# A change to a kernel

A Trainium2 kernel in raw Bass. Each change is traced through the code before it is run; then its result is given, and at the end why.

## The inputs

The reference program's inputs, by name, type and shape:

~~~text
x: float32 [2, 512, 1024]
ctx_4096: float32 [2, 1024, 1024]
g_xattn: float32 [2]
g_ffn: float32 [2]
L0_xattn_x1_scale: float32 [1]
L0_xattn_x1_zp: float32 [1]
L0_xattn_x2_scale: float32 [1]
L0_xattn_x2_zp: float32 [1]
L0_ffn_W_org: float32 [1024, 1024]
L0_ffn_lora_down: float32 [8, 1024, 64]
L0_ffn_lora_up: float32 [8, 64, 1024]
L0_ffn_lora_keys: float32 [8, 128]
L0_ffn_Wq: float32 [128, 1024]
L1_xattn_Wq: float32 [1024, 1024]
L1_xattn_Wk: float32 [1024, 256]
L1_xattn_Wv: float32 [1024, 256]
L1_xattn_Wo: float32 [1024, 1024]
L1_ffn_gate_w: float32 [1025, 3]
L1_ffn_gate_b: float32 [3]
L1_ffn_w1: float32 [3, 1024, 1024]
L1_ffn_b1: float32 [3, 1024]
L1_ffn_w2: float32 [3, 1024, 1024]
L1_ffn_b2: float32 [3, 1024]
~~~

## The kernel

This version passes the check below. Parts that the changes do not touch are left out, as marked.

~~~python
from contextlib import ExitStack
import numpy as np
import concourse.bass as bass
from concourse import mybir
F32 = mybir.dt.float32
BF16 = mybir.dt.bfloat16
I32 = mybir.dt.int32
ALU = mybir.AluOpType
ACT = mybir.ActivationFunctionType
AX = mybir.AxisListType
P = 128
B, S, D = 2, 512, 1024
SC = 1024
KT = D // P
TT = B * S // P
TB = S // P
HALF = 512
E_LORA, R_LORA, K_LORA = 8, 64, 128
ER = E_LORA * R_LORA
JT = ER // P
HEADS, KV_HEADS, HD = 32, 8, 32
REP = HEADS // KV_HEADS
KVD = KV_HEADS * HD
GROUPS = B * KV_HEADS
STEPS = REP * SC // P
EXPERTS, TOPK = 3, 2
SLOTS = B * TOPK
# ... lines 28 to 30 left out
QMAX = 255.0
EPS = 1e-5
WT_LAYOUT = [("kv", 4), ("down", 4), ("org", 8), ("up", 4), ("q", 8), ("o", 8)]
N_WT = sum(n for _, n in WT_LAYOUT)
WT_AT = {name: sum(n for _, n in WT_LAYOUT[:i]) for i, (name, _) in enumerate(WT_LAYOUT)}
# ... lines 36 to 44 stand in the diff
H_BANK = (7, 6, 7, 6, 1, 6, 7, 2)
LQ_BANK = (6, 0)
Q_BANKS = (6, 7, 2, 3)
Q_S = 4
Q_EARLY = 2
Q_TURN = 14
Q_KEYS = 3
# ... lines 52 to 59 left out
def scores_in(item):
    n, count = B * KT - Q_S, STEPS + LEAD
# ... lines 62 to 76 left out
def build(nc, x, ctx_nat, ctx_t, wts, lora_q, lora_keys, scalars, gate_w, w1, b1, w2, b2, out):
    with ExitStack() as ctx:
        def sb(name, shape, dt):
            return ctx.enter_context(nc.sbuf_tensor(name, shape, dt))
        def sem(name):
            return ctx.enter_context(nc.semaphore(name))
        X = sb("X", [P, TT * D], F32)
# ... lines 84 to 86 left out
        V = sb("V", [P, B * KT * KVD], F32)
# ... lines 88 to 90 left out
        xn = [sb(f"xn{i}", [P, D], F32) for i in range(2)]
# ... lines 92 to 95 left out
        zero = sb("zero", [P, 1], F32)
        sc = sb("sc", [P, N_SC], F32)
        rs1 = sb("rs1", [P, 1], F32)
        rs2 = sb("rs2", [P, 1], F32)
        tg = sb("tg", [P, 4], F32)
# ... lines 101 to 107 stand in the diff
        rowq = sb("rowq", [P, TT], F32)
        lq = sb("lq", [P, B], F32)
        keys = sb("keys", [P, E_LORA], F32)
        coef = sb("coef", [1, 4, B * E_LORA], F32)
        coefs = sb("coefs", [1, B, 3], F32)
        cvec = sb("cvec", [P, B * JT], F32)
# ... lines 114 to 117 left out
        gwf = sb("gwf", [P, KT * EXPERTS], F32)
        gwh = sb("gwh", [P, KT * EXPERTS], BF16)
        gwl = sb("gwl", [P, KT * EXPERTS], BF16)
        b1t = sb("b1t", [P, EXPERTS * KT], F32)
        rowabs = sb("rowabs", [P, TT], F32)
        AM = sb("AM", [P, B, 2, TB], F32)
        AS = sb("AS", [P, B, 2], F32)
        rt = sb("rt", [P, B, 4], F32)
        rb = sb("rb", [P, B, EXPERTS], F32)
# ... lines 127 to 130 left out
        rk = sb("rk", [1, B, 7], F32)
        idxf = sb("idxf", [1, B, TOPK], F32)
        idx = sb("idx", [1, B * TOPK], I32)
# ... lines 134 to 140 left out
        kb = [[R[1][:, b * half_r + i * 2 * SC:b * half_r + (i + 1) * 2 * SC] for i in range(2)] for b in range(B)]
        junk_q = R[1][:, half_r:half_r + D]
        CB = R[1][:, 0:half_r].bitcast(F32).rearrange("p (b n) -> p b n", b=B)
# ... lines 144 to 158 left out
        rec, onat = xn[1][:, 0:S], xn[1][:, S:]
        w1_h, w1_l, w2_h, w2_l = R[0], R[1], R[2], R[3]
        hid = R[5][:, :].bitcast(F32)
        b2b = xn[0]
        junk = V[:, 0:D // 2].bitcast(BF16)
        stage_e = stage_w + stage_c
        bank = [ctx.enter_context(nc.psum_tensor(f"bank{i}", [P, HALF], F32)) for i in range(8)]
# ... lines 166 to 171 stand in the diff
        x_in = [sem(f"x_in{i}") for i in range(TT)]
        lqw_in = sem("lqw_in")
        w_first = sem("w_first")
        kv_first = sem("kv_first")
        wt_hi = sem("wt_hi")
# ... lines 177 to 179 left out
        qc_step = sem("qc_step")
        tg_done = sem("tg_done")
        c_act = sem("c_act")
        c_clip = sem("c_clip")
        c_done = sem("c_done")
# ... lines 185 to 190 stand in the diff
        xq_turned = sem("xq_turned")
        xq_t = sem("xq_t")
        kv_step = sem("kv_step")
        rowq_done = sem("rowq_done")
        ln_bias = sem("ln_bias")
# ... lines 196 to 269 left out
        def o_cols(g):
            b, kv = divmod(g, KV_HEADS)
            return slice(kv * D + b * S, kv * D + (b + 1) * S)
# ... lines 273 to 279 left out
        def _(sp):
            def load_weights(first, count):
                for n in range(first, first + count):
                    if n >= 2:
                        sp.wait_ge(wt_done, n - 1)
                    sp.dma_start(stage_w[n % 2][:, :], wts[n]).then_inc(w_in[n % 2], 16)
            def load_context(count):
                for _ in range(count):
                    n = loaded[0]
                    loaded[0] += 1
                    if n >= RING:
                        sp.wait_ge(c_done, n - RING + 1)
                    kind, b, k = CHUNKS[n]
                    sp.dma_start(ring[n % RING], (ctx_t if kind == "T" else ctx_nat)[b, k]).then_inc(c_in[n % RING], 16)
            def load_x(t):
                sp.dma_start(X[:, t * D:(t + 1) * D], x[t]).then_inc(x_in[t], 16)
            loaded = [0]
# ... lines 297 to 317 stand in the diff
                sp.wait_ge(k_lo, 4 * (b + 1))
                for part, src in enumerate(kb[b]):
                    sp.dma_start(k_scr[b, part].rearrange("(c p) s -> p c s", c=2),
                                 src.rearrange("p (c s) -> p c s", c=2)).then_inc(k_out, 16)
            load_context(RING)
            keys_out(0)
            load_context(len(CHUNKS) - loaded[0])
            load_weights(WT_AT["down"], 2)
            sp.wait_ge(c_done, len(CHUNKS))
            sp.dma_start(LQW[:, :], lora_q).then_inc(lqw_in, 16)
            keys_out(1)
            load_weights(WT_AT["down"] + 2, 2)
            load_weights(WT_AT["org"], 8)
            load_weights(WT_AT["up"], 4)
            load_weights(WT_AT["q"], 8)
            def queries_out(b, c):
                sp.wait_ge(q_lo, KT * b + c + 1)
                for part, src in enumerate((qb_h, qb_l)):
                    sp.dma_start(q_scr[c, bass.ds(b, 1), part].rearrange("o p s -> (o p) s"),
                                 src[:, (c % 4) * S:(c % 4 + 1) * S]).then_inc(q_out[c % 4], 16)
            def keys_in(g):
                b, kv = divmod(g, KV_HEADS)
                for row, part in ((0, 0), (32, 1), (64, 0)):
                    sp.dma_start(KS[g % 3][row:row + HD, :],
                                 k_scr[b, part, ds(kv, HD), :]).then_inc(qk_in[g % 3], 16)
            def queries_in(g):
                b, kv = divmod(g, KV_HEADS)
                for row, part in ((0, 0), (32, 0), (64, 1)):
                    sp.dma_start(QS[g % 3][row:row + HD, :].rearrange("p (h s) -> p h s", h=REP),
                                 q_scr[kv, b, part].rearrange("(h d) s -> d h s", h=REP)).then_inc(qk_in[g % 3], 16)
            def rows_in(g):
                sp.wait_ge(row_lo, g + 1)
                for row, src in ((96, row_h), (97, row_l)):
                    sp.dma_start(QS[g % 3][row:row + 1, :].rearrange("o (r n) -> o r n", r=ROWS),
                                 src[:, :]).then_inc(row_in, 16)
            sp.wait_ge(k_out, 16 * 2 * B)
            sp.wait_ge(nat_mm, 2 * TT)
            for g in range(Q_KEYS):
                keys_in(g)
            for item in range(B * KT):
                b, c = divmod(item, KT)
# ... lines 359 to 361 left out
                if c % 2 == 1:
                    load_weights(WT_AT["o"] + item // 2, 1)
                if item < Q_KEYS:
                    sp.wait_ge(q_out[c], 16 * 2)
                    queries_in(item)
            for slot in range(4):
                sp.wait_ge(q_out[slot], 16 * 2 * B * KT // 4)
            for g in range(1, GROUPS):
                rows_in(g)
                if g + 2 < GROUPS:
                    sp.wait_ge(st_mm, STEPS * g)
                    queries_in(g + 2)
                    keys_in(g + 2)
            reg = sp.alloc_register("expert_sp")
            def expert(s):
                sp.wait_ge(idx_done, s // TOPK + 1)
                sp.reg_load(reg, idx[0:1, s:s + 1])
                return sp.snap(reg, min_val=0, max_val=EXPERTS - 1)
            def load_expert(n, w, e, first, last):
                for c in range(first, last):
                    if n + c - N_WT >= RING_E:
                        sp.wait_ge(wt_done, n + c - RING_E + 1)
                    sp.dma_start(stage_e[(n + c - N_WT) % RING_E][:, :],
                                 w[bass.ds(e, 1), c].rearrange("o p n -> (o p) n")).then_inc(expert_in(n + c)[0], 16)
            sp.wait_ge(wt_done, N_WT)
            sp.wait_ge(o_lo, GROUPS)
            sp.wait_ge(st_mm, STEPS * GROUPS)
            e = expert(0)
            load_expert(W1_N(0), w1, e, 0, KT)
            for s in range(SLOTS):
                load_expert(W1_N(s) + KT, w2, e, 0, RING_E)
                if s == 0:
                    sp.wait_ge(turned, 3 * TT - 1)
                else:
                    sp.wait_ge(eo_done, 2 * TB * s)
                sp.dma_start(b2b[:, :], b2[bass.ds(e, 1), :].to_broadcast([P, D])).then_inc(b2_in, 16)
# ... lines 398 to 401 left out
            sp.wait_ge(x_out, 32 * TT)
        @block.gpsimd
        def _(pool):
# ... lines 405 to 410 left out
            def split(n, stage, hi, lo):
                pool.wait_ge(w_in[stage], 16 * ((n - stage) // 2 + 1) if isinstance(n, int) else 8 * n - 8 * stage + 16)
                pool.tensor_tensor(hi, stage_w[stage][:, :], zero[:, :].to_broadcast([P, D]), ALU.add).then_inc(wt_hi, 1)
                pool.wait_ge(wt_hi, n + 1)
                pool.tensor_tensor(lo, stage_w[stage][:, :], hi, ALU.subtract).then_inc(wt_done, 1)
            def split_group(name, hi, lo):
                first, count = WT_AT[name], dict(WT_LAYOUT)[name]
                with pool.Fori(0, count // 2) as i:
                    for j in range(2):
                        at_col = bass.ds(i * (2 * D) + j * D, D)
                        split(first + 2 * i + j, j, hi[:, at_col], lo[:, at_col])
            for i in range(2):
                half = ds(i, HALF)
                pool.wait_ge((w_first, w_in[0])[i], 16)
                pool.tensor_tensor(kv_h[:, half], stage_w[0][:, half], zero[:, :].to_broadcast([P, HALF]),
                                   ALU.add).then_inc((kv_first, wt_hi)[i], 1)
# ... lines 427 to 430 left out
                pool.tensor_tensor(kv_l[:, half], stage_w[0][:, half], kv_h[:, half],
                                   ALU.subtract).then_inc((kv_first, wt_done)[i], 1)
            for n in range(1, 4):
                split(n, n % 2, kv_h[:, ds(n, D)], kv_l[:, ds(n, D)])
            pool.wait_ge(kv_step, B * KT)
            def add_columns(b):
                pool.wait_ge(cb_done, 2 * (b + 1))
                for t in range(b * TB, (b + 1) * TB):
                    pool.wait_ge(x_row, t + 1)
                    xt = X[:, t * D:(t + 1) * D]
                    pool.tensor_tensor(xt, xt, CB[:, b, :], ALU.add).then_inc(x_pre, 1)
            def split_down(i):
                split(WT_AT["down"] + i, i % 2, down_h[:, ds(i, D)], down_l[:, ds(i, D)])
# ... lines 444 to 448 left out
            pool.tensor_tensor(lqw_h, LQW[:, :], zero[:, :].to_broadcast([P, KT * P]), ALU.add).then_inc(lqw_hi, 1)
            pool.wait_ge(lqw_hi, 1)
            pool.tensor_tensor(lqw_l, LQW[:, :], lqw_h, ALU.subtract).then_inc(lqw_done, 1)
# ... lines 452 to 457 left out
            pool.wait_ge(h_mm, B * JT)
            split_group("q", q_h, q_l)
            pool.wait_ge(nat_mm, 2 * TT)
            def stage_values(g):
                if g >= 2:
                    pool.wait_ge(pv_mm, KT * (g - 1))
                b, kv = divmod(g, KV_HEADS)
                src = V[:, b * KT * KVD:(b + 1) * KT * KVD].rearrange("p (t n) -> p t n", t=KT)
                pool.tensor_copy(VS[g % 2].rearrange("p (t n) -> p t n", t=KT), src[:, :, ds(kv, HD)]).then_inc(vs_done, 1)
# ... lines 467 to 469 left out
            def divide(g):
# ... lines 471 to 473 left out
                pool.tensor_tensor(onat, o_raw[g % 2], rec, ALU.mult).then_inc(o_mul, 1)
            def divided_lo(g):
                cols = o_cols(g)
                pool.wait_ge(o_hi, g + 1)
                pool.tensor_tensor(XTl[:, cols], onat, XTh[:, cols], ALU.subtract).then_inc(o_lo, 1)
            for slot in range(4):
                pool.wait_ge(q_out[slot], 16 * 2 * B * KT // 4)
            for g in range(GROUPS):
                for j in range(KT // 2):
# ... lines 483 to 489 left out
                    pool.tensor_tensor(PS[(0, 1, 2, 1)[j]], PB[2 * j % 4], PB[2 * j % 4 + 1], ALU.add).then_inc(p_add, 1)
                    if j % 2 == 1:
                        pool.wait_ge(p_add, 4 * g + j + 1)
                        pool.dma_start(PS[j - 1], PS[1], accum_op=ALU.add).then_inc(ps_sum[j // 2], 16)
# ... lines 494 to 502 left out
            for n in range(N_WT, N_WT + 2 * KT * SLOTS):
# ... lines 504 to 509 left out
                pool.tensor_tensor(lo[:, cols], stage_e[(n - N_WT) % RING_E][:, :], hi[:, cols],
                                   ALU.subtract).then_inc(wt_done, 1)
        @block.tensor
        def _(pe):
            pe.wait_ge(madeb, 2)
            def triple(outs, ah, al, bh, bl, first, last):
                for a, bs in ((ah, bh), (ah, bl), (al, bh)):
                    for o, m in zip(outs, bs):
                        mm = pe.matmul(o, a, m, start=first and a is ah and bs is bh,
                                       stop=last and a is al)
                return mm
            def kv_tile(k, first, again, begin=False):
# ... lines 522 to 525 left out
                for m in range(2):
                    if again:
                        pe.wait_ge(k_lo, 2 * (m + 1))
                    for a, r in ((kv_h, ct_h), (kv_h, ct_l), (kv_l, ct_h)):
# ... lines 530 to 537 left out
                        for h in range(2):
                            mm = pe.matmul(bank[2 * m + h][:, :], w(a, m * P, P), c(r, h * HALF, HALF),
                                           start=first and a is kv_h and r is ct_h, stop=False, skip_group_check=True)
                for t in range(KT):
                    if again and t % 2 == 0:
                        pe.wait_ge((v_act, v_dve)[t // 4], t // 2 % 2 + 1)
                    for a, r in ((ct_h, kv_h), (ct_h, kv_l), (ct_l, kv_h)):
                        mm = pe.matmul(bank[4 + t // 2][:, (t % 2) * KVD:(t % 2 + 1) * KVD], c(a, t * P, P),
                                       w(r, KVD, KVD), start=first and t % 2 == 0 and a is ct_h and r is kv_h,
                                       stop=False, skip_group_check=True)
                return mm
            def keys_values(b):
                for k in range(KT):
                    begin = b == 0 and k == 0
                    if not begin:
                        if b == 0:
                            pe.wait_ge(wt_done, k // 2 + 1)
                        pe.wait_ge(c_done, CHUNKS.index(("T", b, k)) + 1)
# ... lines 556 to 569 left out
                    pe.wait_ge(xq_t, t - 1)
                for k in range(KT):
                    mm = pe.transpose(bank_b[6 + t % 2][:, k * P:(k + 1) * P], XQ[:, t * D + k * P:t * D + (k + 1) * P],
                                      identb[:, :])
                mm.then_inc(xq_turned, 1)
# ... lines 575 to 581 stand in the diff
                                      identf[:, :])
                mm.then_inc(turned, 1)
            def quantised_tile(t):
                pe.wait_ge(xq_t, t + 1)
                if t >= 2:
# ... lines 587 to 608 left out
            def lora_hidden(u):
                b, j = divmod(u, JT)
# ... lines 611 to 616 left out
            pe.wait_ge(c_done, CHUNKS.index(("N", 0, KT - 1)) + 1)
# ... lines 618 to 630 left out
            pe.wait_ge(c_done, len(CHUNKS))
# ... lines 632 to 646 left out
            pe.wait_ge(wt_done, WT_AT["org"])
# ... lines 648 to 666 left out
            def token_tile(m, t, par, w_h, w_l, lora):
# ... lines 668 to 675 left out
                if lora:
                    if isinstance(t, int) and t == 0:
                        pe.wait_ge(h_lo, B * JT)
# ... lines 679 to 697 left out
            def query_item(item, steps=()):
                b, c = divmod(item, KT)
# ... lines 700 to 711 left out
            def first_queries():
                pe.wait_ge(wt_done, WT_AT["o"])
# ... lines 714 to 718 left out
            pe.wait_ge(wt_done, WT_AT["q"])
            token_phase(TT, org_h, org_l, True, before_last=first_queries)
            pe.wait_ge(x_up, 4 * TT)
            def score_step(u):
                g, n = divmod(u, STEPS)
# ... lines 724 to 733 left out
            def over_keys(out_bank, weights, probs, first, last):
                for h in range(REP):
                    mm = pe.matmul(out_bank[h * HD:(h + 1) * HD, :], weights, probs[:, h * S:(h + 1) * S],
                                   start=first, stop=last)
# ... lines 738 to 753 left out
            def output_part(t, k, first, last):
# ... lines 755 to 758 left out
                for n in range(first, last):
# ... lines 760 to 777 left out
            def group(g):
                for t in range(STEPS):
                    kt, h = divmod(t, REP)
# ... lines 781 to 804 left out
            for item in range(Q_EARLY, B * KT):
# ... lines 806 to 810 left out
            pe.wait_ge(q_lo, B * KT)
# ... lines 812 to 816 left out
            def gate_logits(b):
                pe.wait_ge(t_lo, 2 * (2 * TT + TB * (b + 1)))
                pe.wait_ge(rt_read, b)
                for t in range(b * TB, (b + 1) * TB):
                    for k in range(KT):
                        cols = slice(k * D + t * P, k * D + (t + 1) * P)
                        e3 = slice(k * EXPERTS, (k + 1) * EXPERTS)
                        mm = triple([bank[6][:, t * EXPERTS:(t + 1) * EXPERTS]], XTh[:, cols], XTl[:, cols],
                                    [gwh[:, e3]], [gwl[:, e3]], k == 0, k == KT - 1)
# ... lines 826 to 862 left out
            def second_layer(s):
                for i in range(TB):
# ... lines 865 to 868 left out
                    else:
                        pe.wait_ge(rt_read, B)
# ... lines 871 to 897 left out
            second_layer(0)
            first_layer(1, 0)
            second_layer(1)
            with pe.Fori(TOPK, SLOTS) as s:
                first_layer(s, 1)
# ... lines 903 to 909 stand in the diff
                if kind == "T":
                    if b == 1:
                        act.wait_ge(kv_step, k + 1)
                    act.activation(ct_h[:, k * D:(k + 1) * D], ring[n % RING], ACT.Copy).then_inc(c_act, 1)
                else:
                    act.activation(ring[n % RING], ring[n % RING], ACT.Identity, bias=sc[:, SC_Z2:SC_Z2 + 1],
                                   scale=rs2[:, 0:1]).then_inc(c_act, 1)
            def root(n, par):
# ... lines 918 to 926 stand in the diff
                    act.wait_ge(rowq_done, t)
                act.activation(junk_q, XQ[:, t * D:(t + 1) * D], ACT.Copy, accum_out=rowq[:, t:t + 1]).then_inc(rowq_done, 1)
            def kv_out(b):
                act.wait_ge(kv_step, KT * (b + 1))
                for i in (0, 1, 2, 3, 4, 5) if b == 0 else (4, 5, 0, 1, 2, 3):
                    if i < 4:
                        act.activation(kb[b][0][:, i * HALF:(i + 1) * HALF], bank[i][:, :], ACT.Copy).then_inc(k_hi, 1)
                    else:
                        at_v = b * KT * KVD + (i - 4) * HALF
                        act.activation(V[:, at_v:at_v + HALF], bank[i][:, :], ACT.Copy).then_inc(v_act, 1)
            def add_rows(t):
                act.wait_ge(rterm_done, 1)
                act.activation(X[:, t * D:(t + 1) * D], X[:, t * D:(t + 1) * D], ACT.Identity,
                               bias=rterm[:, t:t + 1]).then_inc(x_row, 1)
            def quantised_out(t):
# ... lines 942 to 994 stand in the diff
                act.wait_ge(turned, n + 1)
                for i in range(2):
                    act.activation(xt_tile(XTh, t, i), bank[4 + i][:, :].rearrange("p (k n) -> p k n", k=4),
                                   ACT.Copy).then_inc(t_hi, 1)
# ... lines 999 to 1002 left out
            def scale_rows(t):
                root(TT + t, t % 2)
# ... lines 1005 to 1007 left out
                act.activation(xn[t % 2][:, :], X[:, t * D:(t + 1) * D], ACT.Identity, bias=lnv[t % 2][:, 6:7],
                               scale=lnv[t % 2][:, 5:6]).then_inc(xn_done, 1)
# ... lines 1010 to 1014 left out
            def lora_exp(b):
                act.wait_ge(co_step, 6 * b + 3)
                act.activation(coef[0:1, 1, ds(b, E_LORA)], coef[0:1, 2, ds(b, E_LORA)], ACT.Exp,
                               scale=float(K_LORA) ** -0.5 / S).then_inc(co_exp, 1)
            def hidden_out(u):
                b, j = divmod(u, JT)
                act.wait_ge(cv_done, 2 * (b + 1))
                act.wait_ge(h_mm, u + 1)
                act.activation(HT_h[:, j * D + b * S:j * D + (b + 1) * S], bank[H_BANK[u]][:, :], ACT.Copy,
# ... lines 1024 to 1029 stand in the diff
            for t in range(2, TT):
                turned_out(t - 2)
                scale_rows(t)
            lora_exp(0)
            turned_out(TT - 2)
# ... lines 1035 to 1040 left out
            for u in range(JT, B * JT):
# ... lines 1042 to 1061 left out
            def exp_group(g):
                for t in range(STEPS):
                    kt, h = divmod(t, REP)
# ... lines 1065 to 1068 left out
                    act.activation(PB[kt % 4][:, h * S:(h + 1) * S], bank[t_bank(g, t)][:, :], ACT.Exp,
                                   scale=float(HD) ** -0.5).then_inc(exp_done, 1)
# ... lines 1071 to 1079 left out
            for item in range(B * KT):
# ... lines 1081 to 1091 left out
            root(3 * TT, 0)
            sums_out(GROUPS - 1)
            act.wait_ge(vs_done, GROUPS)
            def weights_hi(first, count):
                for c in range(first, first + count):
# ... lines 1097 to 1110 left out
            for s in range(SLOTS):
# ... lines 1112 to 1114 left out
                for e, func in enumerate((ACT.Tanh, ACT.Gelu, ACT.Silu)):
                    with act.If_eq(reg, e):
                        for f in range(KT):
# ... lines 1118 to 1120 left out
                            act.activation(hid[:, f * S:(f + 1) * S], bank[f % 4][:, :], func,
                                           bias=b1t[:, e * KT + f:e * KT + f + 1]).then_inc(act_done, 1)
# ... lines 1123 to 1127 left out
                if s % TOPK == TOPK - 1:
                    for t in range(b * TB, (b + 1) * TB):
                        for h in range(2):
                            half = ds(h, HALF)
                            act.wait_ge(x_fin, 2 * (TB * s + t - b * TB) + h + 1)
                            act.dma_start(out[t][:, half], X[:, t * D + h * HALF:t * D + (h + 1) * HALF]).then_inc(x_out, 16)
        @block.vector
        def _(dve):
# ... lines 1136 to 1138 left out
            def chunk(n):
                kind, b, k = CHUNKS[n]
                cols = slice(k * D, (k + 1) * D)
                dve.wait_ge(c_act, n + 1)
                if kind == "T":
                    dve.tensor_tensor(ct_l[:, cols], ring[n % RING], ct_h[:, cols], ALU.subtract).then_inc(c_done, 1)
                else:
                    clip_round(ring[n % RING], Q2[b][:, cols], c_clip, b * KT + k, c_done)
            def carry_wait():
                dve.memset(carrier[:, :], 0.0)
            def statistics(n, xt, par, between=lambda: None):
                v = lnv[par]
                carry_wait()
                for h in range(2):
                    dve.bn_stats(stats[par][:, h, :], xt(h)).then_inc(ln_step, 1)
                    if h == 0:
                        between()
                dve.wait_ge(ln_step, 8 * n + 2)
                carry_wait()
                dve.bn_aggr(mv[par][:, :], stats[par][:, :, :]).then_inc(ln_step, 1)
                dve.wait_ge(ln_step, 8 * n + 3)
                dve.tensor_scalar(v[:, 0:1], mv[par][:, 1:2], EPS, None, ALU.add).then_inc(ln_step, 1)
            def root_inverse(n, par):
                v = lnv[par]
                dve.wait_ge(ln_sd, n + 1)
                dve.reciprocal(v[:, 2:3], v[:, 1:2]).then_inc(ln_step, 1)
                dve.wait_ge(ln_step, 8 * n + 5)
                dve.tensor_scalar(v[:, 3:4], v[:, 2:3], v[:, 2:3], v[:, 0:1], ALU.mult, ALU.mult).then_inc(ln_step, 1)
                dve.wait_ge(ln_step, 8 * n + 6)
                dve.tensor_scalar(v[:, 4:5], v[:, 3:4], -0.5, 1.5, ALU.mult, ALU.add).then_inc(ln_step, 1)
                dve.wait_ge(ln_step, 8 * n + 7)
                dve.tensor_scalar(v[:, 5:6], v[:, 4:5], v[:, 2:3], None, ALU.mult).then_inc(ln_step, 1)
                dve.wait_ge(ln_step, 8 * n + 8)
            def apply(n, xt, par, free):
                v = lnv[par]
                root_inverse(n, par)
                free()
                dve.tensor_scalar(xn[par][:, :], xt(None), mv[par][:, 0:1], v[:, 5:6], ALU.subtract,
                                  ALU.mult).then_inc(xn_done, 1)
            def clip_round(buf, dst, clip, n, done):
                dve.tensor_scalar(buf, buf, 0.0, QMAX, ALU.max, ALU.min).then_inc(clip, 1)
                dve.wait_ge(clip, n + 1)
                dve.tensor_scalar(dst, buf, MAGIC, MAGIC + MID, ALU.add, ALU.subtract).then_inc(done, 1)
            def normalise(n, xt, par, free):
                statistics(n, xt, par)
                apply(n, xt, par, free)
            def x_tile(t):
                return lambda h: X[:, t * D:(t + 1) * D] if h is None else X[:, t * D + h * HALF:t * D + (h + 1) * HALF]
            def quantise_x(t):
                dve.wait_ge(xq_sc, t + 1)
                clip_round(xn[t % 2][:, :], XQ[:, t * D:(t + 1) * D], xq_clip, t, xq_done)
            def kv_out(b):
                def values(i):
                    at_v = b * KT * KVD + (2 + i) * HALF
                    dve.tensor_copy(V[:, at_v:at_v + HALF], bank[6 + i][:, :]).then_inc(v_dve, 1)
                def keys_lo(i):
                    dve.wait_ge(k_hi, 4 * b + i + 1)
                    cols = slice(i * HALF, (i + 1) * HALF)
                    dve.tensor_tensor(kb[b][1][:, cols], bank[i][:, :], kb[b][0][:, cols], ALU.subtract).then_inc(k_lo, 1)
                dve.wait_ge(kv_step, KT * (b + 1))
                values(0)
                if b == 0:
                    for i in range(4):
                        keys_lo(i)
                    values(1)
                else:
                    values(1)
# ... lines 1206 to 1261 stand in the diff
                    dve.tensor_scalar(CB[:, b, h * HALF:(h + 1) * HALF], bank[4 + h][:, :], qc[:, 3:4], None,
                                      ALU.mult).then_inc(cb_done, 1)
            def lo_parts(n, t):
                for i in range(2):
                    dve.wait_ge(t_hi, 2 * n + (i + 1))
                    dve.tensor_tensor(xt_tile(XTl, t, i), bank[4 + i][:, :].rearrange("p (k n) -> p k n", k=4),
                                      xt_tile(XTh, t, i), ALU.subtract).then_inc(t_lo, 1)
            def quantised_update(t):
                dve.wait_ge(x_pre, t + 1)
                dve.wait_ge(nat_mm, t + 1)
                for h in range(2):
                    xh = X[:, t * D + h * HALF:t * D + (h + 1) * HALF]
                    dve.scalar_tensor_tensor(out=xh, in0=bank[2 * (t % 2) + h][:, :], scalar=qc[:, 6:7], in1=xh,
# ... lines 1275 to 1281 stand in the diff
                dve.tensor_scalar(v[:, 6:7], mv[t % 2][:, 0:1], v[:, 5:6], -1.0, ALU.mult, ALU.mult).then_inc(ln_bias, 1)
            def lora_mean(b):
                dve.wait_ge(lq_mm, b + 1)
                dve.tensor_reduce(lq[:, b:b + 1], bank[LQ_BANK[b]][:, :], AX.X, ALU.add).then_inc(co_step, 1)
            def lora_shares(b):
# ... lines 1287 to 1290 left out
                dve.tensor_reduce(m, s8, AX.X, ALU.max).then_inc(co_step, 1)
                dve.wait_ge(co_step, 6 * b + 2)
                dve.tensor_scalar(c[2], s8, m, None, ALU.subtract).then_inc(co_step, 1)
                dve.wait_ge(co_exp, b + 1)
                dve.tensor_reduce(total, c[1], AX.X, ALU.add).then_inc(co_step, 1)
                dve.wait_ge(co_step, 6 * b + 4)
                dve.reciprocal(inverse, total).then_inc(co_step, 1)
                dve.wait_ge(co_step, 6 * b + 5)
                dve.tensor_scalar(c[3], c[1], inverse, None, ALU.mult).then_inc(co_step, 1)
# ... lines 1300 to 1304 left out
            def hidden_lo(u):
                b, j = divmod(u, JT)
                cols = slice(j * D + b * S, j * D + (b + 1) * S)
                dve.wait_ge(h_hi, u + 1)
                dve.scalar_tensor_tensor(out=HT_l[:, cols], in0=bank[H_BANK[u]][:, :], scalar=cvec[:, u:u + 1],
                                         in1=HT_h[:, cols], op0=ALU.mult, op1=ALU.subtract).then_inc(h_lo, 1)
# ... lines 1311 to 1329 left out
            for u in range(JT, B * JT):
                hidden_lo(u)
            def token_phase(m0, gain, sums):
                with dve.Fori(0, TT // 2) as i:
                    for j in range(2):
                        t, m = 2 * i + j, 2 * i + (m0 + j)
                        dve.wait_ge(nat_mm, m + 1)
                        for h in range(2):
                            xh = X[:, bass.ds(t * D + h * HALF, HALF)]
                            dve.scalar_tensor_tensor(out=xh, in0=bank[2 * j + h][:, :], scalar=gain, in1=xh,
                                                     op0=ALU.mult, op1=ALU.add).then_inc(x_up, 1)
# ... lines 1341 to 1345 left out
                        normalise(m + TT, lambda h, t=t: X[:, bass.ds(t * D, D)] if h is None
                                  else X[:, bass.ds(t * D + h * HALF, HALF)], j, free)
                        lo_parts(m, t)
            token_phase(TT, tg[:, 2:3], False)
            def invert(g, quarter):
# ... lines 1351 to 1355 left out
                dve.reciprocal(rec[:, cols], p_sum[:, cols]).then_inc(rec_done, 1)
            def maximum(u):
                head, n = divmod(u, 8)
# ... lines 1359 to 1362 left out
                dve.tensor_reduce(mxp[head // REP % 2][:, m, n // 2, n % 2:n % 2 + 1], bank[s_bank(u)][:, :],
                                  AX.X, ALU.max).then_inc(s_max, 1)
                if u % STEPS == STEPS - 1:
# ... lines 1366 to 1369 left out
                    dve.tensor_reduce(mxc[:, :], mxp[g % 2][:, :, :, :].rearrange("p h t k -> p (h t) k"),
                                      AX.X, ALU.max).then_inc(mx_done, 1)
            def row_lows(g):
# ... lines 1373 to 1375 left out
                dve.tensor_tensor(row_l[:, :], bank[turn_bank(g)][0:ROWS, 0:P], row_h[:, :],
                                  ALU.subtract).then_inc(row_lo, 1)
            for ks in KS:
                dve.memset(ks[96:98, :], -1.0).then_inc(minus_row, 1)
            for item in range(B * KT):
# ... lines 1381 to 1386 left out
                dve.tensor_tensor(qb_l[:, cols], bank[Q_BANKS[item % 4]][:, :], qb_h[:, cols], ALU.subtract).then_inc(q_lo, 1)
# ... lines 1388 to 1397 left out
            def output_norm(t, after_statistics):
                m = 2 * TT + t
                dve.wait_ge(nat_mm, m + 1)
                for h in range(2):
                    xh = X[:, t * D + h * HALF:t * D + (h + 1) * HALF]
                    dve.scalar_tensor_tensor(out=xh, in0=bank[2 * (t % 2) + h][:, :], scalar=tg[:, 1:2], in1=xh,
                                             op0=ALU.mult, op1=ALU.add).then_inc(x_up, 1)
                dve.wait_ge(x_up, 2 * (m + 1))
                statistics(m + TT, x_tile(t), t % 2)
# ... lines 1407 to 1415 left out
                apply(m + TT, x_tile(t), t % 2, free)
# ... lines 1417 to 1424 left out
            def absolute_sums(b):
# ... lines 1426 to 1432 left out
                dve.tensor_tensor(AM[:, b, 1, :], rowabs[:, tiles], AM[:, b, 0, :], ALU.subtract).then_inc(am_done, 1)
            def choose_experts(b):
                tiles = slice(b * TB, (b + 1) * TB)
                dve.wait_ge(as_mm, b + 1)
                nxt(dve.tensor_reduce(AS[:, b, :], bank[7][:, b * 2 * TB:(b + 1) * 2 * TB].rearrange("p (a t) -> p a t", t=TB),
                                      AX.X, ALU.add))
                nxt(dve.tensor_scalar(rt[:, b, 0:1], AS[:, b, 0:1], 1.0 / (VISION * D), 1e-8, ALU.mult, ALU.add))
                nxt(dve.reciprocal(rt[:, b, 1:2], rt[:, b, 0:1]))
                nxt(dve.tensor_scalar(rt[:, b, 2:3], AS[:, b, 1:2], 1.0 / ((S - VISION) * D), None, ALU.mult))
                nxt(dve.tensor_tensor(rt[:, b, 3:4], rt[:, b, 2:3], rt[:, b, 1:2], ALU.mult))
                nxt(dve.scalar_tensor_tensor(out=rb[:, b, :], in0=sc[:, SC_GL:SC_GL + EXPERTS], scalar=rt[:, b, 3:4],
                                             in1=sc[:, SC_GB:SC_GB + EXPERTS], op0=ALU.mult, op1=ALU.add))
                dve.wait_ge(lg_mm, b + 1)
                nxt(dve.tensor_tensor(L[:, tiles, :],
                                      bank[6][:, b * TB * EXPERTS:(b + 1) * TB * EXPERTS].rearrange("p (t e) -> p t e", e=EXPERTS),
                                      rb[:, b:b + 1, :].to_broadcast([P, TB, EXPERTS]), ALU.add))
# ... lines 1449 to 1453 left out
                nxt(dve.tensor_tensor(r[3], r[0], r[2], ALU.subtract))
                nxt(dve.tensor_scalar(r[3], r[3], 1.0, None, ALU.add))
# ... lines 1456 to 1463 left out
            def shift_scores():
                nxt(dve.tensor_reduce(rv[:, 0, :], L[:, :, :], AX.X, ALU.max))
                dve.tensor_tensor(L[:, :, :], L[:, :, :], over_experts(rv[:, 0, :]), ALU.subtract).then_inc(rt_shifted, 1)
# ... lines 1467 to 1504 left out
            for s in range(SLOTS):
# ... lines 1506 to 1512 left out
                for f in range(KT):
# ... lines 1514 to 1519 left out
                    dve.tensor_tensor(HT_l[:, cols], hid[:, cols], HT_h[:, cols], ALU.subtract).then_inc(e_lo, 1)
# ... lines 1521 to 1523 left out
                for i in range(TB):
# ... lines 1525 to 1533 left out
                    for h in range(2):
                        hc = slice(h * HALF, (h + 1) * HALF)
                        xh = X[:, t * D + h * HALF:t * D + (h + 1) * HALF]
                        dve.scalar_tensor_tensor(out=xh, in0=b2b[:, hc], scalar=TV[:, j * TT + t:j * TT + t + 1], in1=xh,
                                                 op0=ALU.mult, op1=ALU.add).then_inc(eo_done, 1)
                    for h in range(2):
# ... lines 1540 to 1545 left out
                        dve.scalar_tensor_tensor(out=xh, in0=bank[4 + 2 * (i % 2) + h][:, :],
                                                 scalar=TV[:, j * TT + t:j * TT + t + 1], in1=xh,
                                                 op0=ALU.mult, op1=ALU.add).then_inc(x_fin, 1)
# ... lines 1549 to 1552 left out
def kernel(**a):
# ... lines 1554 to 1556 left out
    def chunks(w):
        n = D // w.shape[1]
        return w.reshape(-1, n, P, w.shape[1]).transpose(0, 2, 1, 3).reshape(-1, P, D)
# ... lines 1560 to 1588 left out
~~~

## The check

Each version is built for the chip and then run in the instruction-level simulator with its race detector on. The run must end, and the outputs must be finite and agree with the reference within bounds. A version can fail by a data race, a semaphore race, a deadlock, NaN or inf, wrong values, a read of memory that it has not written, or a refusal by the build. The simulator fills memory that was never written with NaN and refuses most reads of bytes that still belong to an earlier tile.

## Change 1, to the kernel above

~~~diff
--- before.py
+++ after.py
@@ -36,9 +36,10 @@
 SC_S1, SC_Z1, SC_S2, SC_Z2, SC_GX, SC_GF, SC_GB, SC_GL = 0, 1, 2, 3, 4, 6, 8, 11
 N_SC = 14
 RING_E = 4
-CHUNKS = [("T", 0, k) for k in range(KT)] + [("T", 1, 0), ("T", 1, 1), ("T", 1, 2)]
-for _k in range(KT):
-    CHUNKS += [("N", *divmod(2 * _k + j, KT)) for j in range(2)] + ([("T", 1, _k + 3)] if _k + 3 < KT else [])
+CHUNKS = [("T", 0, k) for k in range(KT)] + [("T", 1, k) for k in range(4)]
+for _n, _k in ((2, 4), (1, 5), (1, 6), (2, 7)):
+    CHUNKS += [("N", *divmod(_m, KT)) for _m in range(len(CHUNKS) - KT - _k, len(CHUNKS) - KT - _k + _n)] + [("T", 1, _k)]
+CHUNKS += [("N", *divmod(_m, KT)) for _m in range(6, B * KT)]
 RING = 6
 CH0 = 2
 WARM = 60
@@ -101,7 +102,7 @@
         qc = sb("qc", [P, 8], F32)
         stats = [sb(f"stats{i}", [P, 2, 6], F32) for i in range(2)]
         mv = [sb(f"mv{i}", [P, 2], F32) for i in range(2)]
-        lnv = [sb(f"lnv{i}", [P, 7], F32) for i in range(2)]
+        lnv = [sb(f"lnv{i}", [P, 8], F32) for i in range(2)]
         p_total = sb("p_total", [P, S], F32)
         carrier = sb("carrier", [P, 1], F32)
         rterm = sb("rterm", [P, TT], F32)
@@ -166,6 +167,7 @@
         bank_b = [b[:, :].bitcast(BF16) for b in bank]
         k_scr = nc.dram_tensor("k_scr", [B, 2, KVD, SC], BF16, kind="Internal").ap()
         q_scr = nc.dram_tensor("q_scr", [KT, B, 2, P, S], BF16, kind="Internal").ap()
+        sc_in = sem("sc_in")
         const_in = sem("const_in")
         w_in = [sem(f"w_in{i}") for i in range(RING_E)]
         c_in = [sem(f"c_in{i}") for i in range(RING)]
@@ -185,6 +187,7 @@
         ln_step = sem("ln_step")
         ln_sd = sem("ln_sd")
         xn_done = sem("xn_done")
+        x_aff = sem("x_aff")
         xq_sc = sem("xq_sc")
         xq_clip = sem("xq_clip")
         xq_done = sem("xq_done")
@@ -297,21 +300,21 @@
             sp.dma_start(stage_w[0][:, 0:HALF], wts[0][:, 0:HALF]).then_inc(w_first, 16)
             load_context(1)
             sp.dma_start(stage_w[0][:, HALF:D], wts[0][:, HALF:D]).then_inc(w_in[0], 16)
+            load_context(2)
+            load_x(0)
+            load_weights(1, 1)
             load_context(1)
-            load_x(0)
-            load_weights(WT_AT["kv"] + 1, 1)
-            load_context(1)
-            sp.dma_start(sc[:, :], scalars.to_broadcast([P, N_SC])).then_inc(const_in, 16)
+            load_x(1)
             sp.dma_start(keys[:, :], lora_keys).then_inc(const_in, 16)
             sp.dma_start(gwf[:, :], gate_w).then_inc(const_in, 16)
             sp.dma_start(b1t[:, :], b1).then_inc(const_in, 16)
-            load_x(1)
             load_context(1)
-            load_weights(WT_AT["kv"] + 2, 1)
+            load_weights(2, 1)
+            load_x(2)
             load_context(1)
-            load_x(2)
-            load_weights(WT_AT["kv"] + 3, 1)
-            for t in range(3, TT):
+            load_weights(3, 1)
+            load_x(3)
+            for t in range(4, TT):
                 load_context(1)
                 load_x(t)
             def keys_out(b):
@@ -575,7 +578,7 @@
             def pair(m):
                 return bank[2 * (m % 2)], bank[2 * (m % 2) + 1]
             def turn_behind(n, par):
-                pe.wait_ge(xn_done, TT + n + 1)
+                pe.wait_ge(xn_done, n + 1)
                 pe.wait_ge(t_lo, 2 * n)
                 for k in range(KT):
                     mm = pe.transpose(bank[4 + k // 4][:, (k % 4) * P:(k % 4 + 1) * P], xn[par][:, k * P:(k + 1) * P],
@@ -903,7 +906,10 @@
                 second_layer(s)
         @block.scalar
         def _(act):
+            act.dma_start(sc[:, :], scalars.to_broadcast([P, N_SC])).then_inc(sc_in, 16)
             act.sem_inc(abs_done, 1)
+            act.wait_ge(sc_in, 16)
+            act.activation(tg[:, :], sc[:, SC_GX:SC_GX + 4], ACT.Tanh).then_inc(tg_done, 1)
             def chunk(n):
                 kind, b, k = CHUNKS[n]
                 act.wait_ge(c_in[n % RING], 16 * (n // RING + 1))
@@ -918,9 +924,11 @@
                 act.wait_ge(ln_step, 8 * n + 4)
                 act.activation(lnv[par][:, 1:2], lnv[par][:, 0:1], ACT.Sqrt).then_inc(ln_sd, 1)
             def scale_x(t):
-                act.wait_ge(xn_done, t + 1)
-                act.activation(xn[t % 2][:, :], xn[t % 2][:, :], ACT.Identity, bias=sc[:, SC_Z1:SC_Z1 + 1],
-                               scale=rs1[:, 0:1]).then_inc(xq_sc, 1)
+                act.wait_ge(x_aff, 2 * (t + 1))
+                if t >= 2:
+                    act.wait_ge(xq_done, t - 1)
+                act.activation(xn[t % 2][:, :], X[:, t * D:(t + 1) * D], ACT.Identity, bias=lnv[t % 2][:, 7:8],
+                               scale=lnv[t % 2][:, 5:6]).then_inc(xq_sc, 1)
             def row_sum(t):
                 act.wait_ge(xq_done, t + 1)
                 if t > 0:
@@ -942,53 +950,60 @@
                 act.wait_ge(xq_turned, t + 1)
                 act.activation(per_tile(XTh)[:, :, t * P:(t + 1) * P],
                                bank_b[6 + t % 2].rearrange("p (k n) -> p k n", k=KT), ACT.Copy).then_inc(xq_t, 1)
-            for n in range(CH0):
-                chunk(n)
-            act.wait_ge(const_in, 64)
-            act.activation(tg[:, :], sc[:, SC_GX:SC_GX + 4], ACT.Tanh).then_inc(tg_done, 1)
-            act.wait_ge(qc_step, 2)
-            for t in range(4):
-                root(t, t % 2)
-                chunk(CH0 + t)
+            def chunks(first, last):
+                for n in range(first, last):
+                    chunk(n)
+            def scaled(t):
                 scale_x(t)
                 if t > 0:
                     row_sum(t - 1)
-            chunk(6)
+            chunks(0, 3)
+            root(0, 0)
+            chunks(3, 4)
+            scaled(0)
+            root(1, 1)
+            chunks(4, 6)
+            scaled(1)
+            root(2, 0)
+            chunks(6, 7)
+            scaled(2)
+            root(3, 1)
+            chunks(7, 8)
+            scaled(3)
             root(4, 0)
+            chunks(8, 9)
             scale_x(4)
+            kv_out(0)
+            chunks(9, 10)
             row_sum(3)
-            chunk(7)
-            chunk(8)
             root(5, 1)
-            scale_x(5)
-            row_sum(4)
-            chunk(9)
-            kv_out(0)
-            chunk(10)
+            chunks(10, 12)
+            scaled(5)
+            act.wait_ge(qc_step, 2)
+            chunks(12, 15)
             root(6, 0)
-            scale_x(6)
-            row_sum(5)
-            for n in (11, 12, 13):
-                chunk(n)
+            chunks(15, 17)
+            scaled(6)
+            chunks(17, 19)
             root(7, 1)
-            scale_x(7)
-            row_sum(6)
-            chunk(14)
-            chunk(15)
+            chunks(19, 20)
+            scaled(7)
+            chunks(20, 22)
             row_sum(7)
             act.wait_ge(rowq_done, TT)
-            chunk(16)
-            for i, n in enumerate(range(17, len(CHUNKS))):
-                chunk(n)
-                if i % 2 == 0:
-                    add_rows(i // 2)
-            kv_out(1)
+            chunks(22, 24)
+            for i in range(TB):
+                chunks(24 + 2 * i, 26 + 2 * i)
+                if i == 1:
+                    kv_out(1)
+                add_rows(i)
+            act.wait_ge(const_in, 48)
             act.wait_ge(c_done, len(CHUNKS))
             def normalise(n, t, par, sums, before_turn=lambda: None, rooted=False):
                 if not rooted:
                     root(n + TT, par)
                 if sums:
-                    act.wait_ge(xn_done, TT + n + 1)
+                    act.wait_ge(xn_done, n + 1)
                     act.wait_ge(abs_done, t + 1)
                     act.activation(junk, xn[par][:, :], ACT.Abs, accum_out=rowabs[:, t:t + 1]).then_inc(abs_done, 1)
                 before_turn()
@@ -1024,6 +1039,8 @@
                                scale=cvec[:, u:u + 1]).then_inc(h_hi, 1)
             for t in range(TT - 1):
                 quantised_out(t)
+                if t < TB:
+                    add_rows(TB + t)
             scale_rows(0)
             quantised_out(TT - 1)
             scale_rows(1)
@@ -1206,56 +1223,78 @@
                     for i in range(4):
                         keys_lo(i)
             def constants():
-                dve.wait_ge(const_in, 64)
+                dve.wait_ge(sc_in, 16)
                 dve.reciprocal(rs1[:, :], sc[:, SC_S1:SC_S1 + 1]).then_inc(qc_step, 1)
                 dve.reciprocal(rs2[:, :], sc[:, SC_S2:SC_S2 + 1]).then_inc(qc_step, 1)
-                dve.tensor_copy(gwh[:, :], gwf[:, :]).then_inc(qc_step, 1)
-                dve.wait_ge(qc_step, 3)
-                dve.tensor_tensor(gwl[:, :], gwf[:, :], gwh[:, :], ALU.subtract).then_inc(qc_step, 1)
                 dve.wait_ge(tg_done, 1)
                 dve.tensor_tensor(qc[:, 0:1], sc[:, SC_S1:SC_S1 + 1], sc[:, SC_S2:SC_S2 + 1], ALU.mult).then_inc(qc_step, 1)
                 dve.tensor_scalar(qc[:, 1:2], sc[:, SC_Z1:SC_Z1 + 1], -1.0, MID, ALU.mult, ALU.add).then_inc(qc_step, 1)
                 dve.tensor_scalar(qc[:, 2:3], sc[:, SC_Z2:SC_Z2 + 1], -1.0, MID, ALU.mult, ALU.add).then_inc(qc_step, 1)
-                dve.wait_ge(qc_step, 7)
+                dve.tensor_scalar(qc[:, 7:8], rs1[:, 0:1], -1.0, None, ALU.mult).then_inc(qc_step, 1)
+                dve.wait_ge(qc_step, 6)
                 dve.tensor_scalar(qc[:, 6:7], qc[:, 0:1], tg[:, 0:1], None, ALU.mult).then_inc(qc_step, 1)
                 dve.tensor_scalar(qc[:, 5:6], qc[:, 1:2], float(D), None, ALU.mult).then_inc(qc_step, 1)
-                dve.wait_ge(qc_step, 9)
+                dve.wait_ge(qc_step, 8)
                 dve.tensor_tensor(qc[:, 3:4], qc[:, 6:7], qc[:, 1:2], ALU.mult).then_inc(qc_step, 1)
                 dve.tensor_tensor(qc[:, 4:5], qc[:, 6:7], qc[:, 2:3], ALU.mult).then_inc(qc_step, 1)
+                dve.wait_ge(qc_step, 10)
+            def gate_parts():
+                dve.wait_ge(const_in, 48)
+                dve.tensor_copy(gwh[:, :], gwf[:, :]).then_inc(qc_step, 1)
+                dve.wait_ge(qc_step, 11)
+                dve.tensor_tensor(gwl[:, :], gwf[:, :], gwh[:, :], ALU.subtract).then_inc(qc_step, 1)
+            def affine(t):
+                v = lnv[t % 2]
+                dve.wait_ge(ln_sd, t + 1)
+                dve.reciprocal(v[:, 2:3], v[:, 1:2]).then_inc(ln_step, 1)
+                dve.wait_ge(ln_step, 8 * t + 5)
+                dve.tensor_scalar(v[:, 3:4], v[:, 2:3], v[:, 2:3], v[:, 0:1], ALU.mult, ALU.mult).then_inc(ln_step, 1)
+                dve.wait_ge(ln_step, 8 * t + 6)
+                dve.tensor_scalar(v[:, 4:5], v[:, 3:4], -0.5, 1.5, ALU.mult, ALU.add).then_inc(ln_step, 1)
+                dve.wait_ge(ln_step, 8 * t + 7)
+                dve.tensor_scalar(v[:, 6:7], v[:, 4:5], v[:, 2:3], qc[:, 7:8], ALU.mult, ALU.mult).then_inc(x_aff, 1)
+                dve.tensor_scalar(v[:, 5:6], v[:, 4:5], v[:, 2:3], rs1[:, 0:1], ALU.mult, ALU.mult).then_inc(ln_step, 1)
+                dve.wait_ge(x_aff, 2 * t + 1)
+                dve.wait_ge(ln_step, 8 * t + 8)
+                dve.tensor_scalar(v[:, 7:8], mv[t % 2][:, 0:1], v[:, 6:7], sc[:, SC_Z1:SC_Z1 + 1], ALU.mult,
+                                  ALU.add).then_inc(x_aff, 1)
             def x_step(t):
                 dve.wait_ge(x_in[t], 16)
                 statistics(t, x_tile(t), t % 2)
                 if t > 0:
                     quantise_x(t - 1)
-                apply(t, x_tile(t), t % 2, lambda: None)
-            for n in range(CH0):
-                chunk(n)
+                affine(t)
+            def chunks(first, last):
+                for n in range(first, last):
+                    chunk(n)
             constants()
-            for t in range(4):
-                x_step(t)
-                chunk(CH0 + t)
-            chunk(6)
+            chunks(0, 3)
+            x_step(0)
+            chunks(3, 4)
+            x_step(1)
+            chunks(4, 6)
+            x_step(2)
+            chunks(6, 7)
+            x_step(3)
+            chunks(7, 8)
             x_step(4)
-            chunk(7)
-            chunk(8)
+            chunks(8, 9)
+            kv_out(0)
+            chunks(9, 10)
             x_step(5)
-            chunk(9)
-            kv_out(0)
-            chunk(10)
+            chunks(10, 15)
             x_step(6)
-            for n in (11, 12, 13):
-                chunk(n)
+            chunks(15, 19)
             x_step(7)
-            chunk(14)
+            chunks(19, 22)
             quantise_x(7)
-            chunk(15)
-            chunk(16)
+            chunks(22, 24)
             dve.wait_ge(rowq_done, TT)
-            dve.wait_ge(qc_step, 11)
             dve.tensor_scalar(rterm[:, :], rowq[:, :], qc[:, 5:6], qc[:, 4:5], ALU.add, ALU.mult).then_inc(rterm_done, 1)
-            for n in range(17, len(CHUNKS)):
-                chunk(n)
+            chunks(24, 28)
             kv_out(1)
+            chunks(28, 32)
+            gate_parts()
             def column_terms(b):
                 dve.wait_ge(cs_mm, b + 1)
                 for h in range(2):
@@ -1275,7 +1314,7 @@
                                              op0=ALU.mult, op1=ALU.add).then_inc(x_up, 1)
                 dve.wait_ge(x_up, 2 * (t + 1))
                 if t >= 2:
-                    dve.wait_ge(xn_done, TT + t - 1)
+                    dve.wait_ge(xn_done, t - 1)
                 statistics(TT + t, x_tile(t), t % 2, lambda: lo_parts(t - 2, t - 2) if t >= 2 else None)
                 root_inverse(TT + t, t % 2)
                 v = lnv[t % 2]
~~~

### Trace

1. Hunks in order.
 - CHUNKS reordered.
 - `lnv` grows to 8 columns.
 - New semaphores `sc_in` and `x_aff`.
 - SP preload order changes; `const_in` now has three DMAs.
 - `turn_behind` waits `xn_done` at n+1.
 - ACT loads `sc` and makes `tg` first.
 - `scale_x` reads X with `lnv` columns 5 and 7.
 - The ACT schedule of chunks, roots, `kv_out` and `add_rows` changes.
 - The ACT `normalise` wait becomes n+1; `add_rows(4..7)` moves into the `quantised_out` loop.
 - DVE `constants` is split, `gate_parts` and `affine` are new, and `qc[:, 7:8]` is new.
 - The DVE schedule changes, and so does the `xn_done` wait in the row update.

2. CHUNKS. T0 takes 0 to 7, T1 k=0..3 takes 8 to 11. Pair (2,4): start 12-8-4=0, so N0, N1 at 12, 13 and T1,4 at 14. (1,5): 15-8-5=2, N2 at 15, T at 16. (1,6): N3 at 17, T at 18. (2,7): 19-8-7=4, N4, N5 at 19, 20 and T1,7 at 21. N6 to N15 fill 22 to 31. Each appears once and the total stays 32; N chunks remain ascending, as `b * KT + k` in `c_clip` needs.

3. SP order. The calls load chunks 0; 1, 2; 3; 4; 5; then 6 to 9 with x4 to x7. Chunk 6 waits `c_done` 1, chunk 9 waits 4. `load_weights(2, 1)` waits `wt_done` 1, fed by Pool from weight 0, which was issued earlier. Chunks 10 to 15 follow; chunk 14 waits `c_done` 9, met before DVE `kv_out(0)`; chunk 15 waits 10, after it. `keys_out(0)` waits `k_lo` 4, which `kv_out(0)` gives. No circle.

4. `const_in` and `sc_in`. Keys, gate and b1 give 48, matching both printed waits. `sc` is waited for through `sc_in` 16 on ACT before Tanh and on DVE before the reciprocals. ACT N chunks use `rs2`; the first is 12, and `act.wait_ge(qc_step, 2)` stands before `chunks(12, 15)`. Closed.

5. Could the interleave of ACT and DVE hang? `root(0, 0)` waits `ln_step` 4. DVE reaches statistics(0) after chunks 0 to 2, the same three ACT has done. `affine(0)` waits `ln_sd` 1, `scale_x(0)` waits `x_aff` 2. DVE then takes chunk 3, statistics(1) and `quantise_x(0)` (`xq_sc` 1); ACT does chunk 3, `scale_x(0)`, `root(1, 1)`.
 Middle trip: ACT issues chunk 8, `scale_x(4)`, `kv_out(0)`, chunk 9, `row_sum(3)`. `row_sum(3)` needs `xq_done` 4, produced in `x_step(4)`. `root(5, 1)` needs 44, from statistics(5) after DVE chunk 9.
 Last: `row_sum(7)` follows ACT chunks up to 21; DVE does `quantise_x(7)` after its own 19 to 21. `add_rows(0)` needs `rterm_done`, issued by DVE after chunks 22, 23 and before 24. `kv_out(1)` on ACT comes after chunk 27, on DVE likewise; T1,7 is chunk 21. The printed waits progress.

6. Reuse of `xn` and `lnv`. `scale_x(2)` writes `xn[0]` and waits `xq_done` 1, so `quantise_x(0)` has finished reading. DVE statistics(2) writes `mv[0]` and `lnv[0][:, 0:1]` after `quantise_x(0)` waited `xq_sc` 1, so the ACT read of columns 5 and 7 is over. Column 1 from `root(2, 0)` follows the reciprocal of tile 0 through `ln_step` 20. Closed.

7. `affine` arithmetic and counts. `ln_step` goes 8t+5 to 8t+8, four increments: columns 2, 3, 4, 5. Column 6 gives `x_aff` 2t+1, column 7 gives 2t+2. Column 7 is read after both waits; ACT's bias is mean × (−rs1·rstd) + Z1 and its scale is rs1·rstd, the same formula as before. `xn_done` loses the eight increments of the first phase, and the three printed waits drop TT. Any remaining users would lie in unprinted lines.

8. `add_rows`. Tiles 0 to 3, then 4 to 7, keep `x_row` ascending. Pool reads X after `x_row`, DVE after `x_pre`. X tile t was read by `scale_x(t)` on ACT and by statistics earlier, ordered through `xq_sc` and `ln_sd`. Closed.

9. `constants`, counted. `rs1` gives 1, `rs2` 2, columns 0, 1, 2 give 3 to 5, column 7 gives 6, columns 6 and 5 give 8, columns 3 and 4 give 10, `gwh` 11, `gwl` 12. The waits at 6, 8, 10, 11 fit.
 Now the new read: `dve.tensor_scalar(qc[:, 7:8], rs1[:, 0:1], -1.0, ...)`. Who orders it after `dve.reciprocal(rs1[:, :], ...).then_inc(qc_step, 1)`? The waits between are only `dve.wait_ge(tg_done, 1)`. `tg_done` is raised by ACT after `sc_in`, and ACT has not waited on `qc_step` by then. The removed `wait_ge(qc_step, 3)` stood in this gap and would have covered count 1; it moved with the gate parts. The next wait, `qc_step` 6, comes after the read.

10. Does program order on VectorE close it? The Trainium skill's VectorE page says the pipeline drain does not make a same-engine read-after-write safe; it measured that one intervening op removes the stale read, and here four stand between. That makes a stale value on silicon unlikely, but it is not a semaphore edge. Elsewhere the printed DVE code puts a wait before such reads: `ln_step`, `co_step`, `x_up`, and `qc_step` 8 for `qc[:, 6:7]`. A detector tracking semaphore edges finds write and read of `rs1` unordered, on every schedule.

11. Weighing. The schedule, counts and buffer reuse close on printed lines. The one new unordered pair is `rs1` written by the reciprocal and read for `qc[:, 7:8]`, near the start of the DVE stream, before any possible late fault. The forecast is a data race report there; the doubt is whether the detector credits in-order execution across the four intervening instructions.

Verdict before the run: it fails with a data race (chance of passing: 24 in 100).

### Result

The version failed with a data race.

~~~text
RaceCondition: Single-core race (core 0)
READ(rs1) without proper synchronization with prior op WRITE(rs1) which is DVE instruction #3, but this READ is only synchronized with DVE instructions through #0.
Prior Instruction I-10925 : DVE Reciprocal wait:S[sc_in]>=16 out=[dt.float32@rs1_set:[[1, 128], [1, 1]]] in=[dt.float32@sc_set:[[14, 128], [1, 1]]]  update:S[qc_step]++1
Current Instruction I-10931 : DVE TensorScalarPtr out=[dt.float32@qc_set+7:[[8, 128], [1, 1]]] in=[dt.float32@rs1_set:[[1, 128], [1, 1]], -1] op0=AluOpType.mult reverse0=False op1=AluOpType.bypass reverse1=False apply_transpose=False is_tensor_scalar_addr=False is_scalar_tensor_tensor=False is_tensor_tensor_scan=False negate_second_output=False  update:S[qc_step]++1
~~~

## Trying a fix

Step 9 of the trace found this fault. READ(rs1) in I-10931 is the product for `qc[:, 7:8]`, WRITE(rs1) in I-10925 is the first reciprocal, DVE instruction #3, and the reader is synchronized only through #0. A `qc_step` wait must stand between them.

~~~diff
--- before.py
+++ after.py
@@ -1227,4 +1227,5 @@
                 dve.reciprocal(rs1[:, :], sc[:, SC_S1:SC_S1 + 1]).then_inc(qc_step, 1)
                 dve.reciprocal(rs2[:, :], sc[:, SC_S2:SC_S2 + 1]).then_inc(qc_step, 1)
+                dve.wait_ge(qc_step, 2)
                 dve.wait_ge(tg_done, 1)
                 dve.tensor_tensor(qc[:, 0:1], sc[:, SC_S1:SC_S1 + 1], sc[:, SC_S2:SC_S2 + 1], ALU.mult).then_inc(qc_step, 1)
~~~

Count 2 covers both reciprocals, and every later `qc_step` increment is ordered after the new wait, so the read of `rs1` is closed and no count moves. It cannot hang: both increments come from instructions already issued. `affine` reads `rs1` and `qc[:, 7:8]` behind the wait for 10. The remaining risk is a second fault hidden behind this early one, likely in left-out users of `xn_done`, `const_in` or the new chunk order. Chance of passing: 80 in 100.

The patched version passed the check.

The run confirms that the semaphore wait removes the report and that no second fault follows in the check; the patched version was not run on a chip. The patch cures the fault and keeps the whole change. Count 2 also waits for the `rs2` reciprocal, which the read of `rs1` does not need, so count 1 would do. The forecast's remark on users of `xn_done` and `const_in` was a guess at left-out lines.

## Why change 1 failed

The rule comes from the message: program order on VectorE is no synchronisation. `tg_done` cannot stand in, since ACT raises it after `sc_in` alone and carries nothing back from VectorE.

In the passing kernel the printed `constants()` read no `rs1`; ACT read it after `act.wait_ge(qc_step, 2)`.

On a chip, likely only the checker objects. The Trainium skill's VectorE page measured that one intervening DVE op removes such a stale read, and four stand here. This pair itself was not run.

The trace in hindsight. Steps 9 and 10 decided it, and step 9's recount of `qc_step` holds.

Step 8 is false in "ordered through `xq_sc` and `ln_sd`" for the statistics reads. ACT itself raises `ln_sd`; what orders those VectorE reads before ACT's `add_rows` is `act.wait_ge(ln_step, 8 * n + 4)` in `root`. The step's finding stands.

The result settles step 11's doubt: the detector gives no credit for in-order execution across four intervening instructions. Step 7 left any unprinted users of `xn_done` open; the patched version keeps the printed waits as the change made them and passes.

To carry over. When instructions are reordered or added, or a wait moves away from them, check each new VectorE read of a value written earlier on VectorE for a semaphore wait or an explicit drain that covers that write, since the checker does not count program order on VectorE.
